# A change to a kernel

A Trainium2 kernel in raw Bass. Each change is traced through the code before it is run; then its result is given, and at the end why.

## The inputs

The reference program's inputs, by name, type and shape:

~~~text
x: float32 [12500, 32]
src: int32 [400000]
dst: int32 [400000]
edge_attr_32: float32 [400000, 32]
L0_gnn_w1_W: float32 [32, 32]
L0_gnn_w1_b: float32 [32]
L0_gnn_w2_W: float32 [32, 32]
L0_gnn_w2_b: float32 [32]
L0_gnn_a: float32 [1, 32]
L2_gnn_W1: float32 [96, 64]
L2_gnn_b1: float32 [64]
L2_gnn_W2: float32 [64, 32]
L2_gnn_b2: float32 [32]
~~~

## The kernel

This version passes the check below. Parts that the changes do not touch are left out, as marked.

~~~python
import concourse.bass as bass
from concourse import mybir
from contextlib import ExitStack
P = 128
N_NODES, N_EDGES, FEAT, HID = 12500, 400000, 32, 64
NH = -(-N_NODES // P)
N_PAD = NH * P
TILES = N_EDGES // P
SUB = 32
BLOCK = 512
N_BLOCKS = -(-(TILES + N_NODES - 1) // BLOCK)
SLOTS = N_BLOCKS * BLOCK
SLOT_COLS = SLOTS // P
PAIR = 2 * SUB
CHUNK = 512
LANES = CHUNK // P
GROUPS = 4
CHUNKS = -(-N_EDGES // CHUNK)
GROUP_CHUNKS = -(-CHUNKS // GROUPS)
GROUP_EDGES = GROUP_CHUNKS * CHUNK
E_PAD = GROUPS * GROUP_EDGES
ATTEND_STEPS, COUNT_SUBS = 4, 10
COUNTED_PAIRS = GROUP_CHUNKS // ATTEND_STEPS * COUNT_SUBS // 2
QUARTER = N_EDGES // GROUPS
STAGES = 3
GROUP = P
# ... lines 27 to 32 stand in the diff
SRC_PIECES = 11
SLOT_BATCH = 31
N_BATCHES = SLOT_COLS // SLOT_BATCH
SLICE = 14
SLICES = [slice(first, first + SLICE) for first in range(0, NH, SLICE)]
STRETCHES = [slice(0, 3 * SLICE), slice(3 * SLICE, 6 * SLICE), slice(6 * SLICE, NH)]
NEG = -1.0e30
EPS = 1e-5
Y0_ROW = FEAT + 2
f32, bf16, i32, u8 = mybir.dt.float32, mybir.dt.bfloat16, mybir.dt.int32, mybir.dt.uint8
f16, u16 = mybir.dt.float16, mybir.dt.uint16
ALU = mybir.AluOpType
ACT = mybir.ActivationFunctionType
AX = mybir.AxisListType
class Names:
    pass
def rows_of(ap):
    return bass.IndirectOffsetOnAxis(ap=ap, axis=0)
def over_features(ap):
    return ap.unsqueeze(2).to_broadcast([P, ap.shape[1], FEAT])
def prepare_constants(nc, sb, sem, pb, D, S):
# ... lines 54 to 65 left out
    zeroed = sem("const_fills_made")
# ... lines 67 to 76 left out
    with nc.Block() as block:
# ... lines 78 to 104 left out
        def _(act):
            act.wait_ge(zeroed, 1)
            act.dma_start(D.slot_flags[:].rearrange("(p i) o -> p (i o)", p=P),
                          zeros[:, 0:(SLOTS + P) // P].bitcast(i32)).then_inc(flags_zero, 16)
            for s in range(COUNTED_PAIRS, SLOTS // PAIR):
                act.dma_start(D.matrix[s], zeros[:].bitcast(u8)[:, 0:NH * PAIR]).then_inc(rest_zero, 16)
            act.wait_ge(rest_zero, 16 * (SLOTS // PAIR - COUNTED_PAIRS))
        @block.gpsimd
        def _(pool):
# ... lines 114 to 132 left out
            pg.affine_select(out=S.group_pick[:], in_=S.group_pick[:], compare_op=ALU.not_equal, fill=1.0,
                             base=0, pattern=[[-FEAT, GROUPS]], channel_multiplier=1).then_inc(made, 1)
            pool.wait_ge(heads_loaded, 32)
            full = tile_head_cols - 1
            last = TILES - 1 - full * P
# ... lines 138 to 141 left out
            for r in range(tile_head_cols):
                n = P if r < full else last
                pg.indirect_dma_start(out=D.slot_flags[:], out_offset=rows_of(theta[0:n, r:r + 1]),
                                      in_=ones_i[0:n, :], in_offset=None).then_inc(flags_set, 16)
            pool.wait_ge(flags_set, 16 * tile_head_cols)
        @block.vector
        def _(dve):
# ... lines 149 to 155 stand in the diff
            dve.wait_ge(keep_made, 1)
            nc.vector.tensor_scalar(neg[:], keep[:], 1.0, -NEG, ALU.subtract, ALU.mult).then_inc(neg_made, 1)
            dve.wait_ge(made, 2)
            nc.vector.tensor_copy(S.ident_bf[:], S.ident[:])
def prepare_slots_and_nodes(nc, sb, sem, pb, D, S):
    C, B = SLOT_COLS, SLOT_BATCH
# ... lines 162 to 165 left out
    full = N_NODES // P
# ... lines 167 to 177 left out
    whole = sb("whole", [C, P], f32)
# ... lines 179 to 185 left out
    count = sb("count", [P, C], f32)
# ... lines 187 to 209 left out
    multiplied = sem("nodes_multiplied")
# ... lines 211 to 216 left out
    gathered = [sem(f"slots_edges{u}_gathered") for u in range(2)]
# ... lines 218 to 226 left out
    steps = [0]
    def link(ins):
        steps[0] += 1
        ins.then_inc(v, 1)
        nc.vector.wait_ge(v, steps[0])
        return steps[0]
# ... lines 233 to 442 left out
    end, begin = S.stat[:, 1], S.mean_scale[:]
# ... lines 444 to 448 left out
    steps = [0]
    def link(ins):
        steps[0] += 1
        ins.then_inc(v, 1)
        nc.vector.wait_ge(v, steps[0])
        return steps[0]
# ... lines 455 to 482 left out
        def _(act):
            act.wait_ge(v, S.root_at)
            nc.scalar.activation(end, tmp[:], ACT.Sqrt).then_inc(rooted, 1)
# ... lines 486 to 488 left out
    ring = sb("ring", [P, 2, GROUPS, LANES], i32)
# ... lines 490 to 504 left out
    stage = sb("stage", [P, STAGES, NH, PAIR], u8)
# ... lines 506 to 510 left out
    first_listed = sem("attend_first_sources_listed")
    listed = [sem(f"attend_sources{u}_listed") for u in range(2)]
    gathered = [sem(f"attend_rows{u}_gathered") for u in range(2)]
# ... lines 514 to 527 left out
    counted = [sem(f"matrix_sub{u}_quarters_counted") for u in range(2)]
# ... lines 529 to 531 left out
    V = 3
# ... lines 533 to 593 left out
            def one(i, t, is_last):
                for m in SHARE[t]:
                    count(i, m)
                turn_back(i, t)
                if not is_last:
                    turn(*after(i, t))
# ... lines 600 to 644 left out
            def one(i, t, is_last):
                for m in SHARE[t][:-1]:
                    compare(i, m)
                scan_scores(i, t)
                compare(i, SHARE[t][-1])
                scan_sums(i, t)
# ... lines 651 to 738 left out
    T, square, mean, spread = T[:, cols], S.square[:, cols], S.stat[:, 0, cols], S.stat[:, 1, cols]
# ... lines 740 to 748 left out
def take_root(nc, act, S, cols, nth):
    act.wait_ge(S.root_go, nth)
    nc.scalar.activation(S.stat[:, 1, cols], S.stat[:, 1, cols], ACT.Sqrt).then_inc(S.root_done, 1)
def finish_attention(nc, sb, sem, pb, D, S):
    S.square = sb("square_finish_attention", [P, NH, FEAT], f32)
    last = sb("last", [P, NH, Y0_ROW], f32)
    cut = sb("cut", [P, GROUPS - 1, Y0_ROW], f32)
    cut_dst = sb("cut_dst", [P, GROUPS - 1, 2], i32)
# ... lines 757 to 759 left out
    side = sb("side", [P, GROUPS, NH], f32)
    other = sb("other", [P, NH], f32)
    total = sb("total", [P, NH], f32)
    part = sb("part", [P, NH, FEAT], f32)
    cuts = sem("finish0_cuts_loaded")
    gathered = S.slice_gathered
    v = sem("finish0_vector_step")
    weighed = sem("finish0_weighed")
    steps, sided = [0], []
    def link(ins):
        steps[0] += 1
        ins.then_inc(v, 1)
        nc.vector.wait_ge(v, steps[0])
        return steps[0]
    with nc.Block() as block:
        @block.sync
        def _(sp):
            for g in range(GROUPS - 1):
                e = (g + 1) * GROUP_EDGES - 1
                sp.dma_start(cut[:, g, :], D.scan0[e:e + 1, :].to_broadcast([P, Y0_ROW])).then_inc(cuts, 16)
                sp.dma_start(cut_dst[:, g, :], D.dst[e:e + 2].unsqueeze(0).to_broadcast([P, 2])).then_inc(cuts, 16)
        @block.gpsimd
        def _(pool):
            for h in range(NH):
                nc.gpsimd.indirect_dma_start(out=last[:, h, :], out_offset=None, in_=D.scan0[:, :],
                                             in_offset=rows_of(S.last_edge[:, h:h + 1])).then_inc(gathered[h // SLICE], 16)
# ... lines 786 to 822 left out
        def _(act):
            for n, cols in enumerate(STRETCHES):
                act.wait_ge(v, sided[n])
                nc.scalar.activation(side[:, :, cols], side[:, :, cols], ACT.Exp).then_inc(weighed, 1)
                take_root(nc, act, S, cols, n + 1)
def propagate(nc, sb, sem, pb, D, S, name, turn, before, after):
# ... lines 829 to 854 stand in the diff
        eng.wait_ge(loaded[u], uses * 16 + 16)
    def counts_as_bits(nth, side):
        return part[:, nth, side].rearrange("p h t (s w) -> p s h t w", s=GROUP_PAIRS)
    def widen_on_act(k, b, u):
        side = SIDES[0]
        raw_ready(nc.scalar, k, b, u, 0)
        for s in range(GROUP_PAIRS):
            last = nc.scalar.copy(counts_as_bits(u % 2, side)[:, s],
                                  raw[:, u, s, side.start * PAIR:side.stop * PAIR].rearrange("p (h w t) -> p h t w", t=2, w=PAIR // 2))
        last.then_inc(widened[0][u], 1)
    def widen_on_dve(k, b, u):
        side = SIDES[1]
        raw_ready(nc.vector, k, b, u, 1)
        pairs_of = raw[:, u].bitcast(u16)[:, :, side.start * (PAIR // 2):side.stop * (PAIR // 2)].rearrange("p s (h w) -> p s h w", w=PAIR // 2)
# ... lines 869 to 887 stand in the diff
            with sp.Fori(first, first + ROUNDS) as k:
                with sp.Fori(0, N_BLOCKS) as b:
                    for u in range(LANES):
                        uses = sp.snap(sp.to_reg(k * N_BLOCKS + b))
                        sp.wait_ge(S.tables_done, 1)
                        for q in range(len(SIDES)):
                            sp.wait_ge(widened[q][u], uses)
# ... lines 895 to 897 left out
        def _(act):
            def keep_sums(k, b, u):
                n, blocks, _ = place_of(k, b, u)
                if u == 0:
                    act.wait_ge(stored, blocks * 16)
                act.wait_ge(spread, n + 1)
                nc.scalar.copy(whole[:, u], p_whole[:, u, 0:FEAT]).then_inc(kept, 1)
                if u == LANES - 1:
# ... lines 906 to 928 stand in the diff
                n, uses, _ = place_of(k, b, u)
# ... lines 930 to 969 stand in the diff
                column = slice(group, group + 1) if isinstance(group, int) else bass.ds(group, 1)
                numbers = slice(group * P, group * P + P) if isinstance(group, int) else bass.ds(group * P, P)
                nc.vector.tensor_scalar(mask[:, u % 2], rows[:, numbers], S.node_col[:, column], 1.0 / COUNT_UNIT, ALU.is_equal, ALU.mult)
                dve.wait_ge(multiplied[len(SIDES) - 1][u % 2], pairs + 1)
                nc.vector.tensor_reduce(added[:, u % 2], p_dense[:, u, 0:3 * FEAT].rearrange("p (c f) -> p f c", c=3),
                                        AX.X, ALU.add).then_inc(summed_parts, 1)
                dve.wait_ge(summed_parts, n + 1)
# ... lines 977 to 1067 stand in the diff
    STEPS = -(-QUARTER // CHUNK)
    TURNS = STEPS // RING
    last_rows = QUARTER - (STEPS - 1) * CHUNK
    ring = sb("ring2", [P, RING, ROWS], i32)
# ... lines 1072 to 1082 left out
    out = sb("out2", [P, 2, ROWS, FEAT], f32)
    w1 = sb("w1_2", [P, PARTS, HALVES, P], f32)
    w2 = sb("w2_2", [P, HALVES, P], f32)
# ... lines 1086 to 1093 stand in the diff
    flagged = [sem(f"judge_flags{b}_loaded") for b in range(2)]
    src_turned, edges_turned, spaced, held = (sem(f"judge_{what}") for what in (
# ... lines 1096 to 1098 left out
    stored = [sem(f"judge_maxima{u}_stored") for u in range(2)]
# ... lines 1100 to 1115 left out
    def before(it, u, many):
        return (it, u - many) if u >= many else (it - 1, u - many + RING)
    def is_last(it, u):
# ... lines 1119 to 1121 left out
    def await_count(eng, signal, count):
        if not (isinstance(count, int) and count <= 0):
            eng.wait_ge(signal, count)
    def awaited(eng, count):
        return count if isinstance(count, int) else eng.snap(eng.to_reg(count))
    def by_lane(turned):
        return turned.rearrange("p (r l) -> p l r", l=ROWS)
    with nc.Block() as block:
        @block.gpsimd
# ... lines 1131 to 1146 stand in the diff
                for part in range(PARTS):
                    sp.dma_start(w1[rows, part, :, rows],
                                 D.W1[part * FEAT:(part + 1) * FEAT, :].rearrange("f (h j) -> f h j", h=HALVES)).then_inc(w_loaded, 16)
# ... lines 1150 to 1152 left out
            def load(it, u):
                first = it * RING * CHUNK + u * CHUNK
# ... lines 1155 to 1166 left out
            def load_flags(it, b):
# ... lines 1168 to 1171 left out
                first = it * RING * CHUNK + 2 * b * CHUNK
                for flags, kept in ((keep, D.keep), (neg, D.neg)):
                    of_each = kept[stretch(first, (GROUPS - 1) * QUARTER + 2 * CHUNK)]
                    of_each = bass.AP(of_each.tensor, of_each.offset, [[QUARTER, GROUPS], [0, FEAT], [1, 2 * CHUNK]])
                    sp.dma_start(flags[:, 2 * b:2 * b + 2].rearrange("p s c -> p (s c)"), of_each).then_inc(flagged[b], 16)
            def one(it, u):
# ... lines 1178 to 1183 stand in the diff
            def lift(it, u):
                here = it * RING + u
# ... lines 1186 to 1189 left out
                for half in range(HALVES):
                    for part, feat in ((2, attr_feat), (1, dst_feat), (0, src_feat)):
                        last = nc.tensor.matmul(p_hid[:, u % 2, half], w1[:, part, half], feat[:, u % 2],
# ... lines 1193 to 1202 left out
            def one(it, u):
                lift(it, u)
                if not (isinstance(it, int) and it + u == 0):
                    send(*before(it, u, 1))
# ... lines 1207 to 1241 left out
            def one(it, u):
                front(it, u)
                if not (isinstance(it, int) and it * RING + u < 2):
                    top(*before(it, u, 2))
# ... lines 1246 to 1249 left out
        def _(act):
            def list_sources(it, u):
                nc.scalar.copy(ring[:, u], S.src_all[:, stretch(it * (RING * ROWS) + u * ROWS, ROWS)]).then_inc(listed, 1)
            def rectify(it, u):
# ... lines 1254 to 1256 left out
                for half in range(HALVES):
                    last = nc.scalar.activation(hidden[:, u % 2, half], p_hid[:, u % 2, half], ACT.Relu, bias=b1[:, half:half + 1])
                last.then_inc(rectified, 1)
            def store(it, u):
                first = it * RING * CHUNK + u * CHUNK
# ... lines 1262 to 1265 left out
                else:
                    for q in range(GROUPS):
                        act.dma_start(along_quarters(D.scan2, first, used)[q],
                                      of_quarters(out[q * FEAT:q * FEAT + used, u % 2])).then_inc(stored[u % 2], 16)
            def one(it, u):
                if not isinstance(it, int) or it < TURNS - 1:
                    act.wait_ge(gathered[u], it * (16 * ROWS) + 16 * ROWS)
                    list_sources(it + 1, u)
# ... lines 1274 to 1281 stand in the diff
                store(TURNS - 1, u)
            for u in range(2):
                act.wait_ge(stored[u], 16 * (STEPS // 2 + (GROUPS - 1) * u))
def finish_judging(nc, sb, sem, pb, D, S):
    S.square = sb("square_finish_judging", [P, NH, FEAT], f32)
# ... lines 1287 to 1289 left out
    part = sb("part", [P, NH, FEAT], f32)
    CUTS = GROUPS - 1
    more = sb("more", [P, NH, FEAT], f32)
    cut = sb("cut2", [P, CUTS, FEAT], f32)
    cut_dst = sb("cut_dst2", [P, CUTS, 2], i32)
    cut_dst_f = sb("cut_dst2_f", [P, CUTS, 2], f32)
    both = sb("both", [P, 2, NH], f32)
    cut_loaded = sem("finish2_cut_loaded")
# ... lines 1298 to 1304 stand in the diff
        ins.then_inc(v, 1)
        nc.vector.wait_ge(v, steps[0])
        return steps[0]
    with nc.Block() as block:
        @block.sync
        def _(sp):
            sp.dma_start(b2[:], D.b2[:].unsqueeze(0).to_broadcast([P, FEAT])).then_inc(b2_loaded, 16)
            for c in range(CUTS):
                e = (c + 1) * QUARTER - 1
                sp.dma_start(cut[:, c], D.scan2[e:e + 1, :].to_broadcast([P, FEAT])).then_inc(cut_loaded, 16)
                sp.dma_start(cut_dst[:, c], D.dst[e:e + 2].unsqueeze(0).to_broadcast([P, 2])).then_inc(cut_loaded, 16)
        @block.gpsimd
        def _(pool):
            for h in range(NH):
                nc.gpsimd.indirect_dma_start(out=best[:, h, :], out_offset=None, in_=D.scan2[:, :],
                                             in_offset=rows_of(S.last_edge[:, h:h + 1])).then_inc(gathered[h // SLICE], 16)
        @block.vector
        def _(dve):
# ... lines 1323 to 1335 left out
            for n, cols in enumerate(SLICES):
# ... lines 1337 to 1343 left out
                normalize(nc.vector, link, S.work, S, S.x, cols, root + n + 1)
        @block.scalar
# ... lines 1346 to 1360 stand in the diff
    D.w1_W, D.w1_b, D.w2_W, D.w2_b, D.a = w1_W, w1_b, w2_W, w2_b, a
    D.W1, D.b1, D.W2, D.b2 = W1, b1, W2, b2
    def dram(name, shape, dt):
        return nc.dram_tensor(name, shape, dt, kind="Internal").ap()
    D.slot_flags = dram("slot_flags", [SLOTS + P, 1], i32)
    D.edge_table = dram("edge_table", [TILES, 2 * P], i32)
    D.keep = dram("keep_flags", [E_PAD], bf16)
    D.neg = dram("neg_flags", [E_PAD], bf16)
    D.inject = dram("inject", [E_PAD + N_PAD, FEAT], f32)
    D.table0 = dram("table0", [N_PAD, 2 * FEAT], f32)
    D.table2 = dram("table2", [N_PAD, FEAT], f32)
    D.matrix = dram("matrix", [SLOTS // PAIR, P, NH * PAIR], u8)
    D.node_rows = dram("node_rows", [SLOT_COLS, P], u8)
    D.goes_on = dram("groups_go_on", [SLOT_COLS, 1], f32)
    D.scan0 = dram("scan0", [E_PAD, Y0_ROW], f32)
    D.scan2 = dram("scan2", [N_EDGES, FEAT], f32)
    D.slot_sums = dram("slot_sums", [SLOTS, FEAT], f32)
    with ExitStack() as whole:
        def keeper(stack, alloc, prefix=""):
            return lambda name, *spec: stack.enter_context(alloc(prefix + name, *spec))
        sb = keeper(whole, nc.sbuf_tensor)
        sem = keeper(whole, nc.semaphore)
        S = Names()
        S.tables_done = sem("tables_done")
        S.root_go, S.root_done = sem("variance_made"), sem("root_taken")
        S.slice_gathered = [sem(f"ends_of_slice{n}_gathered") for n in range(len(SLICES))]
        S.rows_loaded = sem("propagate_rows_loaded")
        S.raw_loaded, S.group_carried = (
            [sem(f"propagate_{what}{u}") for u in range(RAW_BUFFERS)] for what in ("raw_loaded", "group_carried"))
        S.part_widened, S.part_multiplied = (
# ... lines 1391 to 1399 stand in the diff
        S.before = sb("before", [P, P], f32)
        S.group_pick = sb("group_pick", [P, GROUPS], f32)
        S.ramp_hi = sb("ramp_hi", [P, NH], bf16)
        S.ramp_lo = sb("ramp_lo", [P, P], bf16)
# ... lines 1404 to 1410 stand in the diff
            sb(name, [P, NH], i32) for name in ("last_slot", "last_edge", "first_edge"))
        def stage(build, *more):
            if only and build.__name__ not in only:
                return
            with ExitStack() as local:
                prefix = "_".join([build.__name__, *more[:1], ""])
                build(nc, keeper(local, nc.sbuf_tensor, prefix), sem, keeper(local, nc.psum_tensor, prefix), D, S, *more)
        stages = [lambda: stage(prepare_constants)]
        def matrix():
            with ExitStack() as local:
# ... lines 1421 to 1423 left out
                stage(prepare_ends)
                stage(attend_and_count)
# ... lines 1426 to 1436 stand in the diff
    import numpy as _np
# ... lines 1438 to 1450 left out
~~~

## The check

Each version is built for the chip and then run in the instruction-level simulator with its race detector on. The run must end, and the outputs must be finite and agree with the reference within bounds. A version can fail by a data race, a semaphore race, a deadlock, NaN or inf, wrong values, a read of memory that it has not written, or a refusal by the build. The simulator fills memory that was never written with NaN and refuses most reads of bytes that still belong to an earlier tile.

## Change 1, to the kernel above

~~~diff
--- before.py
+++ after.py
@@ -27,6 +27,7 @@
 N_GROUPS = SLOTS // GROUP
 GROUP_PAIRS = GROUP // PAIR
 SPLIT_AT = 24
+WINDOW = BLOCK // P
 COUNT_UNIT = 2.0 ** -24
 SIDES = (slice(0, SPLIT_AT), slice(SPLIT_AT, NH))
 RAW_BUFFERS = LANES
@@ -149,7 +150,7 @@
             nc.vector.memset(zeros[:], 0.0)
             nc.vector.memset(zero_bf[:], 0.0).then_inc(zeroed, 1)
             nc.vector.memset(dst_sb[:, 0:1], -1).then_inc(zeroed, 1)
-            nc.vector.memset(S.src_all[:], 0).then_inc(zeroed, 1)
+            nc.vector.memset(S.src_all, 0).then_inc(zeroed, 1)
             dve.wait_ge(dst_loaded, 32)
             nc.vector.tensor_tensor(keep[:], dst_sb[:, 1:dst_run + 1], dst_sb[:, 0:dst_run],
                                     ALU.is_equal).then_inc(keep_made, 1)
@@ -829,26 +830,50 @@
     ROUNDS = 3
     raw = sb("raw", [P, RAW_BUFFERS, GROUP_PAIRS, NH * PAIR], u8)
     part = sb("part", [P, 2, NH, 2, GROUP // 2], u16)
-    split = sb("split", [P, NH, 3, FEAT], bf16)
+    own_split = sb("split", [P, NH, 3, FEAT], bf16)
     rows = sb("rows", [P, SLOT_COLS * P], u8)
     goes_on = sb("goes_on", [1, SLOT_COLS], f32)
     mask = sb("mask", [P, 2, GROUP], f32)
     added = sb("added", [P, 2, FEAT], f32)
     whole = sb("whole", [P, LANES, FEAT], f32)
-    sums = scaled = S.square = S.base
     p_dense = pb("p_dense", [P, RAW_BUFFERS, 512], f32)
     p_whole = pb("p_whole", [P, RAW_BUFFERS, 512], f32)
+    split_words = NH * 3 * FEAT // 2
+    spare_split = S.spare[:, 0:split_words].bitcast(bf16).rearrange("p (h c f) -> p h c f", c=3, f=FEAT)
+    square = S.spare[:, split_words:split_words + WINDOW * FEAT].rearrange("p (h f) -> p h f", f=FEAT)
     loaded, rows_loaded, widened = S.raw_loaded, S.rows_loaded, S.part_widened
     multiplied, carried = S.part_multiplied, S.group_carried
-    splitted, summed_parts, spread, kept, stored, *gathered = S.group_sems
+    splitted, summed_parts, spread, kept, stored, gathered, normalized, put = S.group_sems
     first = turn * ROUNDS
     v = sem(name + "_vector_step")
-    root = len(STRETCHES) + 1 + turn * (len(SLICES) + 1)
-    steps = [0]
+    ready = [min(N_BLOCKS, -(-(TILES + P * (h + 1)) // BLOCK)) for h in range(NH)]
+    begin, end = ready[0], N_BLOCKS
+    columns = {j: slice(ready.index(j), ready.index(j) + ready.count(j)) for j in range(begin, end + 1)}
+    offset = columns[begin + 1].start - (begin + 1) * WINDOW
+    assert all(columns[j] == slice(j * WINDOW + offset, j * WINDOW + offset + WINDOW) for j in range(begin + 1, end))
+    early = columns[end - 1].start
+    many = len(columns)
+    first_split = turn * (len(SIDES) + (ROUNDS - 1) * many)
+    first_root = len(STRETCHES) + turn * (many + len(SLICES))
+    def split_of(k):
+        return spare_split if (k - first) % 2 else own_split
     def place_of(k, b, u):
         return k * N_GROUPS + b * LANES + u, k * N_BLOCKS + b, k * (N_GROUPS // 2) + b * 2 + u // 2
     def next_of(b, u):
         return (b, u + 1) if u + 1 < LANES else (b + 1, 0)
+    def prior_of(b, u):
+        return (b, u - 1) if u else (b - 1, LANES - 1)
+    def columns_of(j):
+        return columns[j] if isinstance(j, int) else bass.ds(j * WINDOW + offset, WINDOW)
+    def width_of(j):
+        return columns[j].stop - columns[j].start if isinstance(j, int) else WINDOW
+    def gathers_until(k, j):
+        ended = columns[j].stop if isinstance(j, int) else j * WINDOW + (offset + WINDOW)
+        return ended * 16 + k * (16 * NH)
+    def root_of(j):
+        return j + (first_root + 1 - begin)
+    def normalized_until(j):
+        return j + (turn * many + 1 - begin)
     def raw_ready(eng, k, b, u, q):
         _, uses, pairs = place_of(k, b, u)
         eng.wait_ge(multiplied[q][u % 2], pairs)
@@ -869,19 +894,6 @@
         bits = counts_as_bits(u % 2, side)
         nc.vector.tensor_scalar(bits[:, :, :, 0], pairs_of, 255, None, ALU.bitwise_and)
         nc.vector.tensor_scalar(bits[:, :, :, 1], pairs_of, 8, None, ALU.logical_shift_right).then_inc(widened[1][u], 1)
-    def over_groups(eng, k, one, is_last=False):
-        for u in range(LANES):
-            one(k, 0, u, u == 0, False)
-        with eng.Fori(1, N_BLOCKS - 1 if is_last else N_BLOCKS) as b:
-            for u in range(LANES):
-                one(k, b, u, False, False)
-        if is_last:
-            for u in range(LANES):
-                one(k, N_BLOCKS - 1, u, False, u == LANES - 1)
-    def link(ins):
-        steps[0] += 1
-        ins.then_inc(v, 1)
-        nc.vector.wait_ge(v, steps[0])
     with nc.Block() as block:
         @block.sync
         def _(sp):
@@ -906,23 +918,54 @@
                     act.wait_ge(kept, n + 1)
                     act.dma_start(D.slot_sums[bass.ds(b * BLOCK, BLOCK), :].rearrange("(p j) f -> p (j f)", j=LANES),
                                   whole[:].rearrange("p j f -> p (j f)")).then_inc(stored, 16)
-            def one(k, b, u, leads, is_last):
-                if not is_last:
-                    widen_on_act(k, *next_of(b, u))
-                if not leads:
-                    ended = (b, u - 1) if u else (b - 1, LANES - 1)
-                    keep_sums(k, *ended)
-            def round_of(k, is_last):
-                over_groups(act, k, one, is_last)
-                keep_sums(k, N_BLOCKS - 1, LANES - 1)
+            def root(j):
+                act.wait_ge(S.root_go, root_of(j))
+                spread_of = S.stat[:, 1, columns_of(j)]
+                nc.scalar.activation(spread_of, spread_of, ACT.Sqrt).then_inc(S.root_done, 1)
+            def put_out(j):
+                act.wait_ge(normalized, normalized_until(j))
+                full = N_NODES // P
+                if turn and isinstance(j, int) and columns[j].stop > full:
+                    whole_of = slice(columns[j].start, full)
+                    act.dma_start(D.out[full * P:N_NODES, :], S.x[0:N_NODES - full * P, full, :]).then_inc(put, 16)
+                    act.dma_start(D.out[whole_of.start * P:full * P, :].rearrange("(h p) f -> p h f", p=P), S.x[:, whole_of, :]).then_inc(put, 16)
+                    return
+                to = D.out if turn else D.table2
+                nodes = slice(columns[j].start * P, columns[j].stop * P) if isinstance(j, int) else bass.ds(j * (WINDOW * P) + offset * P, WINDOW * P)
+                act.dma_start(to[nodes, :].rearrange("(h p) f -> p h f", p=P), S.x[:, columns_of(j), :]).then_inc(put, 16)
+            def of_block(k, b, is_last=False, done=None):
+                for u in range(LANES):
+                    if not (is_last and u == LANES - 1):
+                        widen_on_act(k, *next_of(b, u))
+                    if not (isinstance(b, int) and b == 0 and u == 0):
+                        keep_sums(k, *prior_of(b, u))
+                    if done is not None and u == 0:
+                        root(done)
+                    if done is not None and u == 2:
+                        put_out(done)
             act.dma_start(rows[:], D.node_rows[:].rearrange("c p -> (c p)").unsqueeze(0).to_broadcast([P, SLOT_COLS * P])).then_inc(rows_loaded, 16)
             act.dma_start(goes_on[:], D.goes_on[:].rearrange("c o -> o c")).then_inc(rows_loaded, 16)
             act.wait_ge(v, 1)
             widen_on_act(first, 0, 0)
-            with act.Fori(first, first + ROUNDS - 1) as k:
-                round_of(k, False)
-            round_of(first + ROUNDS - 1, True)
-            take_root(nc, act, S, slice(0, NH), root)
+            for k in range(first, first + ROUNDS - 1):
+                of_block(k, 0)
+                with act.Fori(1, N_BLOCKS) as b:
+                    of_block(k, b)
+                keep_sums(k, N_BLOCKS - 1, LANES - 1)
+            k = first + ROUNDS - 1
+            of_block(k, 0)
+            with act.Fori(1, begin + 1) as b:
+                of_block(k, b)
+            of_block(k, begin + 1, done=begin)
+            with act.Fori(begin + 2, N_BLOCKS - 1) as b:
+                of_block(k, b, done=b - 1)
+            of_block(k, N_BLOCKS - 1, is_last=True, done=N_BLOCKS - 2)
+            keep_sums(k, N_BLOCKS - 1, LANES - 1)
+            for j in (end - 1, end):
+                root(j)
+                put_out(j)
+            if turn:
+                act.wait_ge(put, 16 * (2 * many + 1))
         @block.tensor
         def _(pe):
             def spread_sums(k, b, u):
@@ -930,40 +973,105 @@
                 pe.wait_ge(S.tables_done, 1)
                 pe.wait_ge(carried[u], uses + 1)
                 nc.tensor.matmul(p_whole[:, u, 0:FEAT], mask[:, u % 2], added[:, u % 2], start=True, stop=True).then_inc(spread, 1)
-            def one(k, b, u, leads, is_last):
+            def multiply(k, u, cols):
+                x = split_of(k)
+                for h in range(cols.start, cols.stop):
+                    last = nc.tensor.matmul(p_dense[:, u, 0:3 * FEAT], part[:, u % 2, h].rearrange("p t w -> p (t w)").bitcast(f16), x[:, h].rearrange("p c f -> p (c f)"),
+                                            start=(h == 0), stop=(h == NH - 1))
+                return last
+            def side_of(k, b, u, q, until=NH):
                 _, uses, _ = place_of(k, b, u)
-                for q, side in enumerate(SIDES):
-                    if leads:
-                        pe.wait_ge(splitted, k * 2 + (q + 1))
-                    pe.wait_ge(widened[q][u], uses + 1)
-                    for h in range(side.start, side.stop):
-                        last = nc.tensor.matmul(p_dense[:, u, 0:3 * FEAT], part[:, u % 2, h].rearrange("p t w -> p (t w)").bitcast(f16), split[:, h].rearrange("p c f -> p (c f)"),
-                                                start=(h == 0), stop=(h == NH - 1))
+                pe.wait_ge(widened[q][u], uses + 1)
+                last = multiply(k, u, slice(SIDES[q].start, min(SIDES[q].stop, until)))
+                if SIDES[q].stop <= until:
                     last.then_inc(multiplied[q][u % 2], 1)
-                    if q == 0 and not leads:
-                        spread_sums(k, *((b, u - 1) if u else (b - 1, LANES - 1)))
-            with pe.Fori(first, first + ROUNDS) as k:
-                over_groups(pe, k, one)
-                spread_sums(k, N_BLOCKS - 1, LANES - 1)
+            def one(k, b, u):
+                side_of(k, b, u, 0)
+                spread_sums(k, *prior_of(b, u))
+                side_of(k, b, u, 1)
+            def first_block(k):
+                for q in range(len(SIDES)):
+                    pe.wait_ge(splitted, first_split + q + 1)
+                    side_of(k, 0, 0, q)
+                for u in range(1, LANES):
+                    one(k, 0, u)
+            def next_block(k):
+                splits = first_split + len(SIDES) + (k - first) * many
+                pe.wait_ge(splitted, splits - 2)
+                side_of(k, 0, 0, 0)
+                spread_sums(k - 1, N_BLOCKS - 1, LANES - 1)
+                side_of(k, 0, 0, 1, early)
+                side_of(k, 0, 1, 0)
+                side_of(k, 0, 1, 1, early)
+                pe.wait_ge(splitted, splits)
+                for u in range(2):
+                    multiply(k, u, slice(early, NH)).then_inc(multiplied[1][u % 2], 1)
+                side_of(k, 0, 2, 0)
+                spread_sums(k, 0, 0)
+                side_of(k, 0, 2, 1)
+                spread_sums(k, 0, 1)
+                one(k, 0, 3)
+            for k in range(first, first + ROUNDS):
+                if k == first:
+                    first_block(k)
+                else:
+                    next_block(k)
+                with pe.Fori(1, N_BLOCKS) as b:
+                    for u in range(LANES):
+                        one(k, b, u)
+            spread_sums(first + ROUNDS - 1, N_BLOCKS - 1, LANES - 1)
         @block.vector
         def _(dve):
-            def split_x(side, follow):
-                x, parts = scaled[:, side], split[:, side]
-                follow(nc.vector.tensor_copy(parts[:, :, 0, :], x))
-                follow(nc.vector.tensor_tensor(x, x, parts[:, :, 0, :], ALU.subtract))
-                follow(nc.vector.tensor_copy(parts[:, :, 1, :], x))
-                follow(nc.vector.tensor_tensor(x, x, parts[:, :, 1, :], ALU.subtract))
+            steps = [0]
+            def stepping(count):
+                done = [0]
+                def step(ins):
+                    done[0] += 1
+                    ins.then_inc(v, 1)
+                    dve.wait_ge(v, count + done[0])
+                return step
+            def counted(many_steps):
+                step = stepping(steps[0])
+                steps[0] += many_steps
+                return step
+            def split_x(k, cols, step):
+                x, parts = S.x[:, cols], split_of(k)[:, cols]
+                step(nc.vector.tensor_copy(parts[:, :, 0, :], x))
+                step(nc.vector.tensor_tensor(x, x, parts[:, :, 0, :], ALU.subtract))
+                step(nc.vector.tensor_copy(parts[:, :, 1, :], x))
+                step(nc.vector.tensor_tensor(x, x, parts[:, :, 1, :], ALU.subtract))
                 nc.vector.tensor_copy(parts[:, :, 2, :], x).then_inc(splitted, 1)
-            link(nc.vector.memset(whole[:], 0.0))
-            if before is None:
-                link(nc.vector.tensor_copy(scaled[:], S.x[:]))
-            else:
-                link(nc.vector.tensor_tensor(scaled[:], S.x[:], over_features(before[:]), ALU.mult))
-            for side in SIDES:
-                split_x(side, link)
-            link(nc.vector.tensor_scalar(S.work[:], S.x[:], 1.25, None, ALU.mult))
-            base = steps[0]
-            V = 2 * (6 if before is None else 7)
+            TAKE, SPLIT, CENTER, FINISH = 2, 4 if before is None else 5, 5, 1
+            def take(k, j, step):
+                cols = columns_of(j)
+                x, work = S.x[:, cols], S.work[:, cols]
+                dve.wait_ge(gathered, gathers_until(k, j))
+                step(nc.vector.tensor_tensor(x, x, over_features(after[:, cols]), ALU.mult))
+                step(nc.vector.scalar_tensor_tensor(work, x, 0.25, work, ALU.mult, ALU.add))
+            def take_and_split(k, j, step):
+                cols = columns_of(j)
+                take(k, j, step)
+                if before is not None:
+                    x = S.x[:, cols]
+                    step(nc.vector.tensor_tensor(x, x, over_features(before[:, cols]), ALU.mult))
+                split_x(k + 1, cols, step)
+            def take_and_center(k, j, step):
+                cols = columns_of(j)
+                take(k, j, step)
+                work, squares = S.work[:, cols], square[:, 0:width_of(j)]
+                mean, variance = S.stat[:, 0, cols], S.stat[:, 1, cols]
+                step(nc.vector.tensor_reduce(mean, work, AX.X, ALU.add))
+                step(nc.vector.tensor_scalar(mean, mean, 1.0 / FEAT, None, ALU.mult))
+                step(nc.vector.tensor_tensor(work, work, over_features(mean), ALU.subtract))
+                step(nc.vector.tensor_tensor(squares, work, work, ALU.mult))
+                step(nc.vector.tensor_reduce(variance, squares, AX.X, ALU.add))
+                nc.vector.tensor_scalar(variance, variance, 1.0 / FEAT, EPS, ALU.mult, ALU.add).then_inc(S.root_go, 1)
+            def finish(j, step):
+                cols = columns_of(j)
+                mean, variance = S.stat[:, 0, cols], S.stat[:, 1, cols]
+                dve.wait_ge(S.root_done, root_of(j))
+                step(nc.vector.reciprocal(mean, variance))
+                nc.vector.tensor_tensor(S.x[:, cols], S.work[:, cols], over_features(mean), ALU.mult).then_inc(normalized, 1)
             def add_group(k, b, u):
                 n, uses, pairs = place_of(k, b, u)
                 group = b * LANES + u
@@ -977,91 +1085,86 @@
                 dve.wait_ge(kept, n)
                 nc.vector.scalar_tensor_tensor(added[0:1, u % 2], whole[0:1, (u - 1) % LANES], goes_on[:, column],
                                                added[0:1, u % 2], ALU.mult, ALU.add).then_inc(carried[u], 1)
-            def one(k, b, u, leads, is_last):
-                if not is_last:
-                    widen_on_dve(k, *next_of(b, u))
+            def one(k, b, u):
+                widen_on_dve(k, *next_of(b, u))
                 add_group(k, b, u)
-            def round_of(k, is_last):
-                done = [0]
-                def step(ins):
-                    done[0] += 1
-                    ins.then_inc(v, 1)
-                    dve.wait_ge(v, k * V + (base + done[0] - first * V))
-                over_groups(dve, k, one, is_last)
-                for n, side in enumerate(SIDES):
-                    columns = side.stop - side.start
-                    dve.wait_ge(gathered[n], k * (16 * columns) + 16 * columns)
-                    dve.wait_ge(splitted, k * 2 + 2)
-                    x = sums[:, side]
-                    step(nc.vector.tensor_tensor(x, x, over_features(after[:, side]), ALU.mult))
-                    step(nc.vector.scalar_tensor_tensor(S.work[:, side], x, 0.25, S.work[:, side], ALU.mult, ALU.add))
-                    if not is_last:
-                        if before is not None:
-                            step(nc.vector.tensor_tensor(x, x, over_features(before[:, side]), ALU.mult))
-                        split_x(side, step)
-                return done[0]
+            def until_first_sums(k):
+                if k > first:
+                    add_group(k, 0, 0)
+                else:
+                    one(k, 0, 0)
+                for u in range(1, LANES):
+                    one(k, 0, u)
+                with dve.Fori(1, begin + 1) as b:
+                    for u in range(LANES):
+                        one(k, b, u)
+            def round_of(k):
+                until_first_sums(k)
+                take_and_split(k, begin, counted(TAKE + SPLIT))
+                with dve.Fori(begin + 1, N_BLOCKS - 1) as b:
+                    for u in range(LANES):
+                        one(k, b, u)
+                    take_and_split(k, b, stepping(b * (TAKE + SPLIT) + (steps[0] - (begin + 1) * (TAKE + SPLIT))))
+                steps[0] += (N_BLOCKS - 2 - begin) * (TAKE + SPLIT)
+                for u in range(LANES):
+                    one(k, N_BLOCKS - 1, u)
+                widen_on_dve(k + 1, 0, 1)
+                for j in (end - 1, end):
+                    take_and_split(k, j, counted(TAKE + SPLIT))
+            def last_round(k):
+                def block(b, step_finish, step_center):
+                    for u in range(LANES):
+                        if isinstance(b, int) and b == N_BLOCKS - 1 and u == LANES - 1:
+                            add_group(k, b, u)
+                        else:
+                            one(k, b, u)
+                        if u == 1:
+                            finish(b - 1, step_finish)
+                    take_and_center(k, b, step_center)
+                until_first_sums(k)
+                each = FINISH + TAKE + CENTER
+                take_and_center(k, begin, counted(TAKE + CENTER))
+                block(begin + 1, counted(FINISH), counted(TAKE + CENTER))
+                with dve.Fori(begin + 2, N_BLOCKS - 1) as b:
+                    count = b * each + (steps[0] - (begin + 2) * each)
+                    block(b, stepping(count), stepping(count + FINISH))
+                steps[0] += (N_BLOCKS - 3 - begin) * each
+                block(N_BLOCKS - 1, counted(FINISH), counted(TAKE + CENTER))
+                finish(end - 1, counted(FINISH))
+                take_and_center(k, end, counted(TAKE + CENTER))
+                finish(end, counted(FINISH))
+            start = counted(2 + 2 * SPLIT)
+            start(nc.vector.memset(whole[:], 0.0))
+            start(nc.vector.tensor_scalar(S.work[:], S.x[:], 1.25, None, ALU.mult))
+            for side in SIDES:
+                if before is not None:
+                    start(nc.vector.tensor_tensor(S.x[:, side], S.x[:, side], over_features(before[:, side]), ALU.mult))
+                split_x(first, side, start)
             widen_on_dve(first, 0, 0)
             dve.wait_ge(rows_loaded, 32 * (turn + 1))
-            with dve.Fori(first, first + ROUNDS - 1) as k:
-                round_of(k, False)
-            steps[0] = base + (ROUNDS - 1) * V + round_of(first + ROUNDS - 1, True)
-            normalize(nc.vector, link, S.work, S, S.x, slice(0, NH), root)
+            for k in range(first, first + ROUNDS - 1):
+                round_of(k)
+            last_round(first + ROUNDS - 1)
         @block.gpsimd
         def _(pool):
-            ready = [min(N_BLOCKS, -(-(TILES + P * (h + 1)) // BLOCK)) for h in range(NH)]
-            with pool.Fori(first, first + ROUNDS) as k:
-                for blocks in sorted(set(ready)):
-                    blocks_stored = pool.snap(pool.to_reg((k * N_BLOCKS + blocks) * 16))
-                    pool.wait_ge(S.tables_done, 1)
-                    pool.wait_ge(stored, blocks_stored)
-                    for h in range(NH):
-                        if ready[h] == blocks:
-                            nc.gpsimd.indirect_dma_start(out=sums[:, h, :], out_offset=None, in_=D.slot_sums[0:blocks * BLOCK, :],
-                                                         in_offset=rows_of(S.last_slot[:, h:h + 1])).then_inc(gathered[0 if h < SPLIT_AT else 1], 16)
-def spread_nodes(nc, sb, sem, pb, D, S):
-    ROWS = 16
-    whole = QUARTER // CHUNK
-    rest = QUARTER - whole * CHUNK
-    stored = sem("spread_table_stored")
-    placed = sem("spread_rows_placed")
-    listed = sem("spread_sources_loaded")
-    cuts_loaded = sem("spread_cut_dst_loaded")
-    cuts_gathered = sem("spread_cut_rows_gathered")
-    cuts_placed = sem("spread_cut_rows_placed")
-    cut_dst = sb("cut_dst", [P, GROUPS], i32)
-    cut_x = sb("cut_x", [P, GROUPS, FEAT], f32)
-    with nc.Block() as block:
-        @block.sync
-        def _(sp):
-            sp.dma_start(D.table2[:, :].rearrange("(h p) f -> p h f", p=P), S.x[:]).then_inc(stored, 16)
-            for q in range(1, GROUPS):
-                sp.dma_start(cut_dst[:, q:q + 1], D.dst[q * QUARTER:q * QUARTER + 1].unsqueeze(0).to_broadcast([P, 1])).then_inc(cuts_loaded, 16)
-            sp.wait_ge(stored, 16)
-            sp.wait_ge(placed, 16 * NH)
-            sp.wait_ge(cuts_gathered, 16 * (GROUPS - 1))
-            for q in range(1, GROUPS):
-                sp.dma_start(D.inject[q * QUARTER:q * QUARTER + 1, :], cut_x[0:1, q, :]).then_inc(cuts_placed, 16)
-            sp.wait_ge(cuts_placed, 16 * (GROUPS - 1))
-        @block.scalar
-        def _(act):
-            for q in range(GROUPS):
-                of_group = D.src[q * QUARTER:(q + 1) * QUARTER]
-                act.dma_start(S.src_all[q * FEAT:(q + 1) * FEAT, 0:whole * ROWS].rearrange("r (k l) -> r k l", l=ROWS),
-                              of_group[0:whole * CHUNK].rearrange("(k r l) -> r k l", l=ROWS, r=FEAT)).then_inc(listed, 16)
-                act.dma_start(S.src_all[q * FEAT:q * FEAT + rest // ROWS, whole * ROWS:(whole + 1) * ROWS],
-                              of_group[whole * CHUNK:].rearrange("(r l) -> r l", l=ROWS)).then_inc(listed, 16)
-            act.wait_ge(listed, 32 * GROUPS)
-        @block.gpsimd
-        def _(pool):
-            for h in range(NH):
-                nc.gpsimd.indirect_dma_start(out=D.inject[:, :], out_offset=rows_of(S.first_edge[:, h:h + 1]),
-                                             in_=S.x[:, h, :], in_offset=None).then_inc(placed, 16)
-            pool.wait_ge(cuts_loaded, 16 * (GROUPS - 1))
-            pool.wait_ge(stored, 16)
-            for q in range(1, GROUPS):
-                nc.gpsimd.indirect_dma_start(out=cut_x[:, q, :], out_offset=None, in_=D.table2[:, :],
-                                             in_offset=rows_of(cut_dst[:, q:q + 1])).then_inc(cuts_gathered, 16)
-            pool.wait_ge(placed, 16 * NH)
+            def spread_rows(j):
+                pool.wait_ge(normalized, normalized_until(j))
+                for h in range(columns[j].start, columns[j].stop):
+                    nc.gpsimd.indirect_dma_start(out=D.inject[:, :], out_offset=rows_of(S.first_edge[:, h:h + 1]),
+                                                 in_=S.x[:, h, :], in_offset=None).then_inc(S.rows_placed, 16)
+            for k in range(first, first + ROUNDS):
+                spreads = turn == 0 and k == first + ROUNDS - 1
+                for j in range(begin, end + 1):
+                    if j > begin:
+                        pool.wait_ge(gathered, gathers_until(k, j - 1))
+                    pool.wait_ge(stored, (k * N_BLOCKS + j) * 16)
+                    for h in range(columns[j].start, columns[j].stop):
+                        nc.gpsimd.indirect_dma_start(out=S.x[:, h, :], out_offset=None, in_=D.slot_sums[0:j * BLOCK, :],
+                                                     in_offset=rows_of(S.last_slot[:, h:h + 1])).then_inc(gathered, 16)
+                    if spreads and j > begin:
+                        spread_rows(j - 1)
+                if spreads:
+                    spread_rows(end)
 def judge_edges(nc, sb, sem, pb, D, S):
     ROWS, HALVES, PARTS = 16, 2, 3
     RING = 4
@@ -1086,8 +1189,15 @@
     b1 = sb("b1_2", [P, HALVES], f32)
     p_hid = pb("p_hid", [P, 2, HALVES, CHUNK], f32)
     p_msg = pb("p_msg", [P, 2, CHUNK], f32)
+    cut_dst = sb("cut_dst", [P, GROUPS], i32)
+    cut_x = sb("cut_x", [P, GROUPS, FEAT], f32)
     begun = sem("judge_first_states_made")
     w_loaded = sem("judge_weights_loaded")
+    cuts_loaded = sem("spread_cut_dst_loaded")
+    cuts_gathered = sem("spread_cut_rows_gathered")
+    cuts_placed = sem("spread_cut_rows_placed")
+    first_listed = sem("judge_first_sources_listed")
+    all_loaded = sem("judge_sources_loaded")
     listed = sem("judge_sources_listed")
     gathered = [sem(f"judge_rows{u}_gathered") for u in range(RING)]
     loaded = [sem(f"judge_edges{u}_loaded") for u in range(RING)]
@@ -1131,16 +1241,24 @@
         def _(pool):
             def gather(it, u):
                 freed = awaited(pool, it * RING + (u - RING + 1))
-                listings = awaited(pool, it * RING + (u + 1))
+                listings = awaited(pool, it * RING + (u + 1 - RING))
                 pool.wait_ge(begun, 1)
                 await_count(pool, src_turned, freed)
                 await_count(pool, listed, listings)
                 for lane in range(ROWS):
                     nc.gpsimd.indirect_dma_start(out=src_rows[:, u, lane, :], out_offset=None, in_=D.table2[:, :],
                                                  in_offset=rows_of(ring[:, u, lane:lane + 1])).then_inc(gathered[u], 16)
+            pool.wait_ge(S.group_sems[-1], 16 * (N_BLOCKS + 1 - (TILES + P - 1) // BLOCK))
+            pool.wait_ge(first_listed, 16 * GROUPS)
+            pool.wait_ge(cuts_loaded, 16 * (GROUPS - 1))
+            for q in range(1, GROUPS):
+                nc.gpsimd.indirect_dma_start(out=cut_x[:, q, :], out_offset=None, in_=D.table2[:, :],
+                                             in_offset=rows_of(cut_dst[:, q:q + 1])).then_inc(cuts_gathered, 16)
             over_steps(pool, gather)
         @block.sync
         def _(sp):
+            for q in range(1, GROUPS):
+                sp.dma_start(cut_dst[:, q:q + 1], D.dst[q * QUARTER:q * QUARTER + 1].unsqueeze(0).to_broadcast([P, 1])).then_inc(cuts_loaded, 16)
             sp.wait_ge(begun, 1)
             for q in range(GROUPS):
                 rows = slice(q * FEAT, (q + 1) * FEAT)
@@ -1178,6 +1296,11 @@
                 load(it, u)
                 if u % 2 == 0:
                     load_flags(it, u // 2)
+            sp.wait_ge(S.rows_placed, 16 * NH)
+            sp.wait_ge(cuts_gathered, 16 * (GROUPS - 1))
+            for q in range(1, GROUPS):
+                sp.dma_start(D.inject[q * QUARTER:q * QUARTER + 1, :], cut_x[0:1, q, :]).then_inc(cuts_placed, 16)
+            sp.wait_ge(cuts_placed, 16 * (GROUPS - 1))
             over_steps(sp, one)
         @block.tensor
         def _(pe):
@@ -1274,8 +1397,17 @@
                 rectify(it, u)
                 if not (isinstance(it, int) and it * RING + u < 2):
                     store(*before(it, u, 2))
-            for u in range(RING):
-                list_sources(0, u)
+            rest = QUARTER - (STEPS - 1) * CHUNK
+            for q in range(GROUPS):
+                act.dma_start(ring[q * FEAT:(q + 1) * FEAT],
+                              D.src[q * QUARTER:q * QUARTER + RING * CHUNK].rearrange("(u r l) -> r u l", l=ROWS, r=FEAT)).then_inc(first_listed, 16)
+            for q in range(GROUPS):
+                of_quarter = D.src[q * QUARTER:(q + 1) * QUARTER]
+                act.dma_start(S.src_all[q * FEAT:(q + 1) * FEAT, 0:(STEPS - 1) * ROWS].rearrange("r (k l) -> r k l", l=ROWS),
+                              of_quarter[0:(STEPS - 1) * CHUNK].rearrange("(k r l) -> r k l", l=ROWS, r=FEAT)).then_inc(all_loaded, 16)
+                act.dma_start(S.src_all[q * FEAT:q * FEAT + rest // ROWS, (STEPS - 1) * ROWS:STEPS * ROWS],
+                              of_quarter[(STEPS - 1) * CHUNK:].rearrange("(r l) -> r l", l=ROWS)).then_inc(all_loaded, 16)
+            act.wait_ge(all_loaded, 32 * GROUPS)
             act.wait_ge(w_loaded, WEIGHTS)
             over_steps(act, one)
             for u in range(RING - 2, RING):
@@ -1298,7 +1430,7 @@
     b2_loaded = sem("finish2_b2_loaded")
     gathered = S.slice_gathered
     v = sem("finish2_vector_step")
-    root = len(STRETCHES) + 1
+    root = len(STRETCHES) + N_BLOCKS - (TILES + P - 1) // BLOCK
     steps = [0]
     def link(ins):
         steps[0] += 1
@@ -1346,15 +1478,6 @@
         def _(act):
             for n, cols in enumerate(SLICES):
                 take_root(nc, act, S, cols, root + n + 1)
-def write_out(nc, sem, D, S):
-    stored = sem("output_stored")
-    full = N_NODES // P
-    with nc.Block() as block:
-        @block.sync
-        def _(sp):
-            sp.dma_start(D.out[0:full * P, :].rearrange("(h p) f -> p h f", p=P), S.x[:, 0:full, :]).then_inc(stored, 16)
-            sp.dma_start(D.out[full * P:N_NODES, :], S.x[0:N_NODES - full * P, full, :]).then_inc(stored, 16)
-            sp.wait_ge(stored, 32)
 def graph_layers(nc, x, src, dst, attr, w1_W, w1_b, w2_W, w2_b, a, W1, b1, W2, b2, out, upto=99, only=None):
     D = Names()
     D.x, D.src, D.dst, D.attr, D.out = x, src, dst, attr, out
@@ -1391,9 +1514,12 @@
             [[sem(f"propagate_part{q}_{what}{u}") for u in range(many)] for q in range(len(SIDES))]
             for what, many in (("widened", RAW_BUFFERS), ("multiplied", 2)))
         S.group_sems = [sem("propagate_" + what) for what in (
-            "x_split", "parts_summed", "groups_spread", "groups_kept", "block_stored", "sums0_gathered", "sums1_gathered")]
+            "x_split", "parts_summed", "groups_spread", "groups_kept", "block_stored", "sums_gathered", "columns_normalized", "columns_put_out")]
+        S.rows_placed = sem("spread_rows_placed")
         S.x = sb("x_sb", [P, NH, FEAT], f32)
-        S.base = sb("base", [P, NH, FEAT], f32)
+        S.spare = sb("spare", [P, NH * FEAT + E_PAD // P + 2 * LANES], f32)
+        S.base = S.spare[:, 0:NH * FEAT].rearrange("p (h f) -> p h f", f=FEAT)
+        S.src_all = S.spare[:, NH * FEAT:].bitcast(i32)
         S.stat = sb("stat", [P, 2, NH], f32)
         S.ident = sb("ident", [P, P], f32)
         S.ident_bf = sb("ident_bf", [P, P], bf16)
@@ -1404,7 +1530,6 @@
         S.slot_id = sb("slot_id", [P, SLOT_COLS], f32)
         S.node_col = sb("node_col", [P, SLOT_COLS], f32)
         S.node_id = sb("node_id", [P, NH], f32)
-        S.src_all = sb("src_all", [P, E_PAD // P + 2 * LANES], i32)
         S.has_edges, S.mean_scale, S.norm_scale = (
             sb(name, [P, NH], f32) for name in ("has_edges", "mean_scale", "norm_scale"))
         S.last_slot, S.last_edge, S.first_edge = (
@@ -1426,11 +1551,10 @@
             S.work = sb("work", [P, NH, FEAT], f32)
         stages += [matrix, lambda: stage(finish_attention),
                    lambda: stage(propagate, "mean", 0, None, S.mean_scale),
-                   lambda: stage(spread_nodes), lambda: stage(judge_edges), lambda: stage(finish_judging),
+                   lambda: stage(judge_edges), lambda: stage(finish_judging),
                    lambda: stage(propagate, "norm", 1, S.norm_scale, S.norm_scale)]
         for run in stages[:upto]:
             run()
-        write_out(nc, sem, D, S)
 _INS = ["x", "src", "dst", "edge_attr_32", "L0_gnn_w1_W", "L0_gnn_w1_b", "L0_gnn_w2_W", "L0_gnn_w2_b", "L0_gnn_a",
         "L2_gnn_W1", "L2_gnn_b1", "L2_gnn_W2", "L2_gnn_b2"]
 def kernel(**inputs):
~~~

### Trace

**1. The diff in order.**
- `WINDOW = 4`. The `memset` of `S.src_all` now takes a view.
- `propagate`: `own_split` and `spare_split` alternate. `square` is a slice of `S.spare`. `gathered` is one semaphore; `normalized` and `put` are new. Tables `ready`, `columns` and new counts for `splitted` and roots appear.
- Act: `root` and `put_out` inside the blocks. PE: `first_block` and `next_block`. DVE: `take_and_split`, `take_and_center`, `finish`. Pool: gathers go to `S.x`, and `spread_rows` writes `D.inject`.
- `spread_nodes` and `write_out` are removed.
- `judge_edges`: new `cut_dst`, `cut_x`, a wait on `S.group_sems[-1]`, direct loads of `ring` and `S.src_all`, cut rows placed by SP.
- `finish_judging`: new `root`. Allocation: `S.spare` carries `S.base` and `S.src_all`; `S.rows_placed` is added.

**2. Constants.** TILES = 400000/128 = 3125 and NH = 98. N_BLOCKS = ceil(15624/512) = 31. `ready[0]` = ceil(3253/512) = 7, so `begin` = 7 and `end` = 31. `columns[7]` = 0:3, `columns[8]` = 3:7, and `offset` = 3 - 32 = -29. `columns[30]` = 91:95 and `columns[31]` = 95:98. The assert holds for j = 8..30. `early` = 91. Keys 7..31 give `many` = 25.

**3. Views of `S.spare`.** Its width is 98*32 + 3136 + 8 = 6280 words. `split_words` = 4704, and bitcast to bf16 this is 9408 = 98*3*32. `square` is 4704:4832, inside the tensor and apart from the split. Does this destroy sources needed later? It overwrites `src_all` columns 0:1696. Judge reloads columns 0:3120 on all 32 partitions of each quarter, and `act.wait_ge(all_loaded, 32 * GROUPS)` precedes `list_sources`. The tail columns 3120:3136 are untouched by propagation, so they hold what they held before. Space is about even: `base` plus `src_all` equals `spare`, and judge gains 528 bytes.

**4. `splitted`.** Turn 0 starts with 2 increments. Round k adds 25. For k = first+1, `splits` = 27 and the early wait is 25, meaning j = 7..29 are split, columns below 91. PE multiplies only up to `early`, then waits for 27 and finishes both lanes. Lanes 0 and 1 accumulate in separate 2 KiB banks, so neither `start=True` clears the other. `first_split` for turn 1 is 2 + 50 = 52, which agrees.

**5. Does the round change form a cycle?** DVE needs gather 31, hence `stored` for block 30, hence `spread_sums(k-1, 30, 3)`. PE does that spread after waiting for only 25 splits and `widened[0][0]`, which Act produces at the end of `of_block(30)`. DVE widens lane 1 before the last two takes. No wait there depends on split 31. In lanes 2 and 3, Act widens (0,2) before `keep_sums(k,0,0)`, and DVE widens (0,2) before adding group 1. The chain runs forward.

**6. Can a gather overwrite `S.x` still being split?** Gather j in round k waits for `stored`, which follows `kept`, `spread` and `carried`, all after DVE's steps of the previous round. `take` waits for `stop*16 + k*1568`, and Pool issues window j+1 only after `gathers_until(k, j - 1)`, so no later gather can fill the count. The two split buffers alternate, and the one written in round k was last read in round k-1.

**7. Last round.** DVE step counts: first centering 2+5, then 1+7 = 8 per block, matching `each`. `root_of(7)` = 4 follows the three stretches. Act calls `root(b-1)` at u = 0, DVE calls `finish(b-1)` after u = 1, and Act calls `put_out` at u = 2 after waiting for `normalized`. Each producer precedes its consumer. The square scratch is consumed under stepped waits.

**8. Increments of `put` in turn 0.** `put_out` is called for 7 by `of_block(k, begin + 1, done=begin)`. The loop b = 9..29 calls it for 8..28, which is 21 calls. `of_block(30)` calls it for 29, and the tail calls it for 30 and 31. The sum is 1+21+1+2 = 25. Is there an extra DMA for the ragged column? The branch starts `if turn and ...`, and turn is 0, so each call issues one DMA with 16. `put` reaches 400. The Trainium skill's "DMA: Bandwidth & Descriptors" says that a completed DMA contributes its full 16, with no surplus.

**9. Who waits on it next?** The unpack `splitted, summed_parts, spread, kept, stored, gathered, normalized, put = S.group_sems` has eight names for eight semaphores, so `S.group_sems[-1]` is `put`. Judge's Pool stream begins with `pool.wait_ge(S.group_sems[-1], 16 * (N_BLOCKS + 1 - (TILES + P - 1) // BLOCK))`. (3125+127)//512 = 3252//512 = 6. The expression is 16*(31+1-6) = 16*26 = 416.

**10. Is the floor perhaps meant to give 7?** It gives 6, since 7*512 = 3584. The sibling line in `finish_judging`, `len(STRETCHES) + N_BLOCKS - (TILES + P - 1) // BLOCK`, gives 3+25 = 28, which matches 25 windows. So the judge wait counts one window too many. The final wait `16 * (2 * many + 1)` = 816 equals 25 + 26 DMAs, so the surplus DMA belongs to turn 1 alone.

**11. Could anything raise `put` from 400 to 416?** The remaining increments sit in `propagate` with turn 1, a stage built after judging. No printed line in judging touches it. Pool stops there. `cuts_gathered` is never raised, so SP stops at `sp.wait_ge(cuts_gathered, 48)`, and no row gathers are issued, so Act, PE and DVE starve too.

**12. Remaining places.** `listed` shifted by RING agrees with the direct `ring` load under `first_listed`. `rows_placed` reaches 16*98, all of Pool's spreads. `first_root` in turn 1 is 3+25+7 = 35, consistent with seven slices.

**13. Weighing.** Views, splits, gathers and steps close in propagation. The wait for 416 on a semaphore that stops at 400 is met on every schedule, right at the start of judging. The forecast is a hang there, before any output is produced.

Verdict before the run: it deadlocks (chance of passing: 3 in 100).

### Result

The version deadlocked.

~~~text
DeadlockException: Deadlock detected!
simulate(): machine quiescent with 14 timeline(s) still parked — deadlock:
  Core 0: PL waits for ACT, ACT waits for PL.
  The program has branches, so an instruction said to be still to come may never run.
  Core 0: PL is stuck at I-10704 (EventSemaphore, just before kernel.py:1255): propagate_columns_put_out (Sem138) is 400 and must be >= 416. ACT I-13141 (DMACopy, kernel.py:935) would add 16, but comes 251 
~~~

## Trying a fix

Steps 8 to 11 found this fault: PL is parked on `propagate_columns_put_out` at 400, needing 416. The first number is the 25 windows of turn 0, the second the `N_BLOCKS + 1` in judge's wait. The ACT DMACopy named, in a message cut after "251", is likely turn 1's. The count must be 25.

~~~diff
--- before.py
+++ after.py
@@ -1249,5 +1249,5 @@
                     nc.gpsimd.indirect_dma_start(out=src_rows[:, u, lane, :], out_offset=None, in_=D.table2[:, :],
                                                  in_offset=rows_of(ring[:, u, lane:lane + 1])).then_inc(gathered[u], 16)
-            pool.wait_ge(S.group_sems[-1], 16 * (N_BLOCKS + 1 - (TILES + P - 1) // BLOCK))
+            pool.wait_ge(S.group_sems[-1], 16 * (N_BLOCKS - (TILES + P - 1) // BLOCK))
             pool.wait_ge(first_listed, 16 * GROUPS)
             pool.wait_ge(cuts_loaded, 16 * (GROUPS - 1))
~~~

The wait becomes 16 * (31 - 6) = 400, exactly what turn 0 supplies, so every store into `D.table2` has landed before the cut rows are gathered. Turn 1's own wait for 816 and the `root` of 28 already agree with 25 windows. The remaining risk is a fault the hang hid in judging or in turn 1, such as the reload of `S.src_all`; the printed counts there close, so passing is likely. Chance of passing: 89 in 100.

The patched version passed the check.

The run confirms that the wait for 400 is met and that judging, `finish_judging` and turn 1 pass the check; the patched version was not run on a chip. The patch cures the fault: the wait equals the 25 stores of turn 0. It adds no surplus order and gives up no part of the change. `root` in `finish_judging` already holds the right count, so no other printed place needs mending.

## Why change 1 failed

The deciding rule comes from the code: a wait must not exceed the increments that can precede it. Where no other wait orders them, it must also not ask for less than all the stores that the later gathers read. Before the change, `spread_nodes` stored `D.table2` with one DMA and waited for `stored` at 16, so no window count entered.

A chip would hang too (not run). The Trainium skill's page "Debugging Trainium Hangs" lists unsatisfiable semaphore waits as a cause of hangs.

The trace in hindsight. The forecast was right, and steps 8, 9 and 11 decided it. One sentence of step 6 names the wrong index: it says that Pool issues window j+1 only after `gathers_until(k, j - 1)`, which holds but is weaker than what the code does. The code waits for `gathers_until(k, j - 1)` before window j, so window j+1 waits for `gathers_until(k, j)`. Within a round, the step's conclusion that no later gather can fill the count needs that index. Between rounds it rests on the wait for `stored`. The slip does not touch the forecast.

Step 5 rests partly on the left-out lines of SP's loads in `propagate`, and steps 3, 11 and 12 rest partly on left-out parts of judging. The first result settles that turn 0 of `propagate` issues and completes its 25 stores, so no hang lies there. It does not test the judging steps after the wait or turn 1. The patched version's pass covers those, in the simulator only, and no second fault showed behind the hang.

To carry over. When a change moves a completion wait into a later stage, count the increments issued before that stage for each turn, and compare them with the wait's closed formula evaluated in numbers, floor divisions and ragged extra DMAs included.
